# A change to a kernel

A Trainium2 kernel in raw Bass. Each change is traced through the code before it is run; then its result is given, and at the end why.

## The inputs

From the reference program:

~~~python
kernel_name = 'mk_xattn_ffn_d2_seqx_r4_5405a5'
~~~

The reference program's inputs, by name, type and shape:

~~~text
x: float32 [16, 100, 512]
ctx_512: float32 [16, 361, 128]
L0_xattn_Wq: float32 [2048, 512]
L0_xattn_w_kc_q: float32 [16, 128, 384]
L0_xattn_w_kc_kv: float32 [16, 128, 128]
L0_xattn_W_qr: float32 [16, 384, 64]
L0_xattn_W_kr: float32 [16, 128, 64]
L0_xattn_Wo: float32 [512, 2048]
L0_ffn_w_gate_up: float32 [4096, 512]
L0_ffn_w_proj: float32 [512, 2048]
L1_xattn_Wq: float32 [512, 512]
L1_xattn_Wkv_expand: float32 [1024, 128]
L1_xattn_Wout: float32 [512, 512]
L1_ffn_gate_weight: float32 [32, 512]
L1_ffn_gate_up_proj: float32 [32, 384, 512]
L1_ffn_down_proj: float32 [32, 512, 192]
L1_ffn_layer_alpha: float32 []
~~~

## The kernel

This version passes the check below. Parts that the changes do not touch are left out, as marked.

~~~python
from contextlib import ExitStack
import numpy as np
import concourse.bass as bass
from concourse import mybir
ALU = mybir.AluOpType
ACT = mybir.ActivationFunctionType
AX = mybir.AxisListType.X
F32 = mybir.dt.float32
F16 = mybir.dt.float16
BF16 = mybir.dt.bfloat16
P = 128
BATCH, SEQ, DIM = 16, 100, 512
TOK = BATCH * SEQ
KT = DIM // P
CB = 4
CH = CB * SEQ
NCH = BATCH // CB
KEYS, DC = 361, 128
KEYT = [128, 128, KEYS - 256]
HEADS, HK, DCQ, RD = 16, 128, 384, 64
# ... lines 21 to 23 left out
QG = 64
HD = DIM // HEADS
NEXP, INTER, TOPK, TAU = 32, 192, 8, 0.05
PAIRS = NEXP // 2
LN_EPS = 1e-5
RMS_EPS = float(np.finfo(np.float32).eps)
MASKED = -1e30
class Steps:
    def __init__(self, core, name, per=1, depth=0):
        self.sem, self.per, self.depth = core.sem(name), per, depth
    def start(self, engine):
        engine.sem_inc(self.sem, self.per * self.depth)
    def after(self, n, part=None):
        return n * self.per + self.depth * self.per + (self.per if part is None else part)
    def room(self, n):
        return n * self.per + self.per
class Slots:
    def __init__(self, core, name, slots, per, depth=0):
        self.of = [Steps(core, f"{name}{p}", per, depth) for p in range(slots)]
    def start(self, engine):
        for s in self.of:
            s.start(engine)
    def __getitem__(self, p):
        return self.of[p]
class Core:
    def __init__(self, nc, whole):
        self.nc, self.whole = nc, whole
    def sem(self, name):
        return self.whole.enter_context(self.nc.semaphore(name))
    def sb(self, ctx, name, shape, dt):
# ... lines 54 to 99 stand in the diff
        kv = core.sb(ctx, "kv_stage", [P, 2, 3, DC], F32)
# ... lines 101 to 214 stand in the diff
        kckv = core.sb(ctx, "kckv", [P, 2, DC], F32)
# ... lines 216 to 373 stand in the diff
    HP = HEADS // 2
    STEPS = CB * GROUPS
    TURNS = HP + 3 * STEPS + KT
    qr_sum, qr_hi = Steps(core, "qr_sum"), Steps(core, "qr_hi")
    qp_sum, qp_hi, qp_lo = Steps(core, "qp_sum"), Steps(core, "qp_hi"), Steps(core, "qp_lo")
    t_free = Steps(core, "turn_bank_taken", depth=2)
    kv_in = Slots(core, "kv_parts_in", 2, per=16)
    scored = Steps(core, "scored")
    peak = Steps(core, "score_peak")
    powered = Steps(core, "exp_done", per=2, depth=2)
    inverse, weighed = Steps(core, "denominator_inverse"), Steps(core, "probs_normal")
    p_turned, p_hi = Steps(core, "probs_turned", per=3), Steps(core, "probs_hi", per=3)
    pv, ctx_hi, ctx_lo = Steps(core, "pv_sum", depth=2 * GROUPS), Steps(core, "ctx_hi"), Steps(core, "ctx_lo", depth=1)
    o_sum, o_copied, o_turned = Steps(core, "o_sum"), Steps(core, "o_copied", depth=2), Steps(core, "o_turned")
    with ExitStack() as ctx:
# ... lines 389 to 394 left out
        small = core.sb(ctx, "sm0", [SEQ, 3, 3, 4], F32)
# ... lines 396 to 401 left out
        with nc.Block() as block:
            @block.sync
            def _(sp):
                with sp.Fori(0, BATCH // 2) as i:
                    for p in range(2):
# ... lines 407 to 409 left out
                        sp.dma_start(kvp[:, p].rearrange("p q j d -> p (q j d)"), core.kv_parts[b]
                                     ).then_inc(kv_in[p].sem, 16)
            @block.tensor
            def _(pe):
# ... lines 414 to 436 left out
                def scores(c, s, e):
                    bi, g = divmod(s, GROUPS)
                    if e == 0:
                        pe.wait_ge(kv_in[bi % 2].sem, kv_in[bi % 2].after(c * (CB // 2) + bi // 2))
# ... lines 441 to 449 left out
                def turn(c, s, u):
# ... lines 451 to 623 left out
def ternary_weights(core, w_dram):
    nc = core.nc
    D = 3
    w_in = Slots(core, "tern_in", D, per=16)
    rounded, spread = Steps(core, "tern_rounded", per=3, depth=D), Steps(core, "tern_spread")
    scaled, masked, made = Steps(core, "tern_scale"), Steps(core, "tern_mask"), Steps(core, "tern_magnitude", per=2)
    stepped, final = Steps(core, "tern_step"), Steps(core, "tern_final", depth=D)
    with ExitStack() as ctx:
# ... lines 632 to 638 left out
        ps = core.banks(ctx, "tern_ps", D)
        with nc.Block() as block:
            @block.sync
            def _(sp):
                with sp.Fori(0, UNITS // D) as i:
                    for p in range(D):
                        sp.wait_ge(rounded.sem, rounded.room(i * D + p))
                        sp.dma_start(w[:, p, :], w_dram[i * D + p]).then_inc(w_in[p].sem, 16)
# ... lines 647 to 658 left out
            def _(pe):
                with pe.Fori(0, UNITS // D) as i:
                    for p in range(D):
                        n = i * D + p
                        pe.wait_ge(rounded.sem, rounded.after(n, 2))
                        nc.tensor.matmul(ps[p][:, :], core.gsum[:, :], a[:, p, :], start=True, stop=True
                                         ).then_inc(spread.sem, 1)
# ... lines 666 to 719 left out
    made, lo = Steps(core, "hidden_product", depth=2), Steps(core, "hidden_lo", depth=2)
    summed, squared = Steps(core, "square_sum"), Steps(core, "squared", depth=2)
    sq_turned, inv = Steps(core, "square_rows"), Steps(core, "inverse_rms", per=6)
    rooted, sq_free = Steps(core, "rms_rooted"), Steps(core, "squares_free", depth=1)
# ... lines 724 to 733 left out
        g_ps = core.banks(ctx, "gate_ps", 2)
# ... lines 735 to 797 left out
                def high(c, t):
                    act.wait_ge(made.sem, made.after(c * HT + t))
                    nc.scalar.activation(hh[:, 0, t, :], hf[:, t % 2, :], ACT.Copy).then_inc(act_hi.sem, 1)
# ... lines 801 to 844 left out
                def low(c, t):
                    dve.wait_ge(act_hi.sem, act_hi.after(c * HT + t))
                    nc.vector.tensor_tensor(hh[:, 1, t, :], hf[:, t % 2, :], hh[:, 0, t, :], ALU.subtract
                                            ).then_inc(lo.sem, 1)
                def inverse(c):
                    k = [0]
                    def done(ins):
                        k[0] += 1
                        ins.then_inc(inv.sem, 1)
                        dve.wait_ge(inv.sem, inv.after(c, k[0]))
# ... lines 855 to 884 left out
    w_in, w_hi, w_lo = core.sem("w1_in"), core.sem("w1_hi"), core.sem("w1_lo")
# ... lines 886 to 891 left out
    turned, p_hi = Steps(core, "turned1", per=4), Steps(core, "p1_hi", per=4)
# ... lines 893 to 898 left out
        wq = core.sb(ctx, "w1_q", [P, 2, KT, DIM], F16)
        wo = core.sb(ctx, "w1_o", [P, 2, KT, DIM], F16)
        wkv = core.sb(ctx, "w1_kv", [P, 2, 2, DIM], F16)
        lat = core.sb(ctx, "lat", [P, 2, 2, CH], F16)
# ... lines 903 to 1057 left out
            def _(pool):
                with pool.Fori(0, NCH) as c:
                    for bi in range(CB):
                        pool.wait_ge(inverse.sem, inverse.after(c * CB + bi))
                        nc.gpsimd.tensor_tensor(pr[:, bi % 3], pr[:, bi % 3],
                                                sm[:, bi % 3, 2, :].unsqueeze(2).to_broadcast([SEQ, HEADS, SEQ]),
                                                ALU.mult).then_inc(weighed.sem, 1)
# ... lines 1065 to 1123 left out
    top, cut, turned, copied = core.sem("route_top"), core.sem("route_cut"), core.sem("route_turned"), core.sem("route_copied")
# ... lines 1125 to 1133 left out
        mx, den, total, best, empty, pick, first, norm = (per_tok[:, k, :] for k in range(8))
        cT = core.sb(ctx, "combine_T", [NEXP, TOK], F32)
        ps = core.banks(ctx, "logit_ps", 1)[0]
# ... lines 1137 to 1143 left out
            def _(sp):
                sp.dma_start(gf[:, :, :], t["gateT"].rearrange("(k p) e -> p k e", p=P)).then_inc(in_, 16)
                sp.dma_start(alpha[:, :], t["alpha"].to_broadcast([SEQ, 1])).then_inc(in_, 16)
                sp.wait_ge(copied, NCH)
                sp.dma_start(core.combine, cT[:, :]).then_inc(done_dma, 16)
                sp.wait_ge(done_dma, 16)
# ... lines 1150 to 1178 left out
                def done(ins):
                    n[0] += 1
                    ins.then_inc(chain, 1)
                    dve.wait_ge(chain, n[0])
# ... lines 1183 to 1228 left out
def experts(core, t):
    nc = core.nc
    SL, BODY = PAIRS * NCH, 2 * NCH
    w_in, c_in = Steps(core, "expert_in", per=32), Slots(core, "combine_in", 2, per=64)
# ... lines 1233 to 1235 left out
    made, h_hi, h_lo = Steps(core, "h2", depth=2), Steps(core, "h2_hi", depth=2), Steps(core, "h2_lo", depth=2)
    down, added = Steps(core, "down2", per=KT, depth=1), Steps(core, "added2", per=2, depth=1)
    cleared = core.sem("acc_cleared")
    with ExitStack() as ctx:
# ... lines 1240 to 1247 left out
        g_ps = core.banks(ctx, "g2_ps", 2)
# ... lines 1249 to 1262 left out
        with nc.Block() as block:
# ... lines 1264 to 1321 left out
            def _(act):
# ... lines 1323 to 1328 left out
                def high(i, l, u):
                    n, b = slot(i, l) * 3 + u, (l * 3 + u) % 2
                    act.wait_ge(made.sem, made.after(n))
                    nc.scalar.activation(hh[:, l % 2, 0, u, :], hf[:, b, :], ACT.Copy).then_inc(h_hi.sem, 1)
# ... lines 1333 to 1380 left out
            def _(dve):
# ... lines 1382 to 1384 left out
                def split_lo(q, wp, k, n):
                    f = slice(k * P, (k + 1) * P)
                    dve.wait_ge(w_hi.sem, w_hi.after(q, 2 * k + 1))
                    nc.vector.scalar_tensor_tensor(wg[:, wp, 1, k, :], stage_gu[:, k, :], W2, wg[:, wp, 0, k, :],
                                                   ALU.mult, ALU.subtract).then_inc(w_lo.sem, 1)
                    dve.wait_ge(w_hi.sem, w_hi.after(q, 2 * k + 2))
                    nc.vector.scalar_tensor_tensor(wd[:, wp, 1, :, f], stage_d[:, :, f], W2, wd[:, wp, 0, :, f],
                                                   ALU.mult, ALU.subtract).then_inc(w_lo.sem, 1)
                def product(i, l, u):
# ... lines 1394 to 1397 left out
                    nc.vector.scalar_tensor_tensor(hf[:, b, :], sg[:, b, :], 1.0 / W2, u_ps[b][:, 0:CH],
                                                   ALU.mult, ALU.mult).then_inc(made.sem, 1)
                def low(i, l, u):
                    n, b = slot(i, l) * 3 + u, (l * 3 + u) % 2
                    dve.wait_ge(h_hi.sem, h_hi.after(n))
                    nc.vector.tensor_tensor(hh[:, l % 2, 1, u, :], hf[:, b, :], hh[:, l % 2, 0, u, :], ALU.subtract
                                            ).then_inc(h_lo.sem, 1)
                def add(i, l):
                    ch = l % NCH
                    for m in range(0, KT, 2):
                        dve.wait_ge(down.sem, down.after(slot(i, l), m + 2))
                        acc = core.accT[:, m:m + 2, ch * CH:(ch + 1) * CH]
                        nc.vector.tensor_tensor(acc, d_ps[:, m:m + 2, 0:CH], acc, ALU.add).then_inc(added.sem, 1)
# ... lines 1411 to 1431 left out
def finish(core, out):
    nc = core.nc
    copied, turned = Steps(core, "end_copied"), Steps(core, "end_turned", depth=2)
# ... lines 1435 to 1437 left out
    with ExitStack() as ctx:
        cols = core.sb(ctx, "end_cols", [P, 2, KT, SEQ], F32)
        ps = core.banks(ctx, "end_ps", 2)
        with nc.Block() as block:
            @block.scalar
            def _(act):
                with act.Fori(0, BATCH // 2) as i:
                    for p in range(2):
                        b = i * 2 + p
                        act.wait_ge(turned.sem, turned.room(b))
                        nc.scalar.activation(cols[:, p], core.accT[:, :, bass.ds(b * SEQ, SEQ)], ACT.Copy
                                             ).then_inc(copied.sem, 1)
            @block.tensor
            def _(pe):
                turned.start(pe)
                with pe.Fori(0, BATCH // 2) as i:
                    for p in range(2):
# ... lines 1455 to 1460 left out
                        last.then_inc(turned.sem, 1)
            @block.vector
            def _(dve):
                added.start(dve)
                with dve.Fori(0, BATCH // 2) as i:
                    for p in range(2):
                        b = i * 2 + p
                        dve.wait_ge(turned.sem, turned.after(b))
# ... lines 1469 to 1480 left out
def rope_tables():
# ... lines 1482 to 1484 left out
    sin, cos = (np.repeat(fn(f), 2, axis=-1).astype(np.float32) for fn in (np.sin, np.cos))
# ... lines 1486 to 1488 left out
def build(nc, t, out):
    with ExitStack() as whole:
        core = Core(nc, whole)
        core.kv_parts = nc.dram_tensor("kv_parts", [BATCH, P, 4 * 3 * DC], F16, kind="Internal").ap()
        core.lat_parts = nc.dram_tensor("lat_parts", [P, 2, TOK], F16, kind="Internal").ap()
        core.combine = nc.dram_tensor("combine", [NEXP, TOK], F32, kind="Internal").ap()
        core.x_rows = core.sb(whole, "x_rows", [SEQ, BATCH, DIM], F32)
        core.hT_hi = core.sb(whole, "hT_hi", [P, KT, TOK], F16)
        core.hT_lo = core.sb(whole, "hT_lo", [P, KT, TOK], F16)
        core.ident = core.sb(whole, "ident", [P, P], F32)
        core.ident_b = core.sb(whole, "ident_b", [P, P], BF16)
        core.gsum = core.sb(whole, "gsum", [P, P], BF16)
# ... lines 1501 to 1510 stand in the diff
            core.N_hi = core.sb(layer, "N_hi", [P, HEADS, DIM], F16)
# ... lines 1512 to 1518 stand in the diff
            core.wt = core.sb(layer, "wt", [P, UNITS, DIM], BF16)
            ternary_weights(core, t["tern"])
            ffn0(core)
        layer_norm(core, "ln2")
        attention1(core, t)
        layer_norm(core, "ln3")
        core.accT = core.sb(whole, "accT", [P, KT, TOK], F32)
        route(core, t)
        experts(core, t)
        finish(core, out)
def laid_out(i):
    f = {k: np.asarray(v) for k, v in i.items()}
    cos, sin = rope_tables()
# ... lines 1532 to 1561 left out
~~~

## The check

Each version is built for the chip and then run in the instruction-level simulator with its race detector on. The run must end, and the outputs must be finite and agree with the reference within bounds. A version can fail by a data race, a semaphore race, a deadlock, NaN or inf, wrong values, a read of memory that it has not written, or a refusal by the build. The simulator fills memory that was never written with NaN and refuses most reads of bytes that still belong to an earlier tile.

## Change 1, to the kernel above

~~~diff
--- before.py
+++ after.py
@@ -54,46 +54,146 @@
         return ctx.enter_context(self.nc.sbuf_tensor(name, shape, dt))
     def banks(self, ctx, name, n, dt=F32):
         return [ctx.enter_context(self.nc.psum_tensor(f"{name}{i}", [P, 512], dt)) for i in range(n)]
-def constants(core, tabs):
+def constants(core, pool):
+    nc, made = core.nc, core.made
+    n = [0]
+    def alone(ins):
+        n[0] += 1
+        ins.then_inc(made, 1)
+        pool.wait_ge(made, n[0])
+    def identity():
+        alone(nc.gpsimd.memset(core.ident[:, :], 0.0))
+        alone(nc.gpsimd.affine_select(out=core.ident[:, :], in_=core.ident[:, :], compare_op=ALU.not_equal,
+                                      fill=1.0, base=0, pattern=[[-1, P]], channel_multiplier=1))
+        assert n[0] == IDENT_MADE
+    def others():
+        alone(nc.gpsimd.memset(core.unseen[:, :, :], 0.0))
+        alone(nc.gpsimd.memset(core.ones[:, :], 1.0))
+        alone(nc.gpsimd.memset(core.gsum[:, :], 0.0))
+        for e in range(NEXP):
+            alone(nc.gpsimd.memset(core.descend[:, e:e + 1], float(NEXP - e)))
+        alone(nc.gpsimd.affine_select(out=core.unseen[:, :, :], in_=core.unseen[:, :, :], compare_op=ALU.is_ge,
+                                      fill=1.0, base=0, pattern=[[0, 4], [-1, SEQ]], channel_multiplier=1))
+        alone(nc.gpsimd.tensor_scalar(core.causal[:, :, :], core.unseen[:, :, :], MASKED, None, ALU.mult))
+        for g in range(P // QG):
+            alone(nc.gpsimd.memset(core.gsum[g * QG:(g + 1) * QG, g * QG:(g + 1) * QG], 1.0))
+        alone(nc.gpsimd.tensor_copy(core.ident_b[:, :], core.ident[:, :]))
+    return identity, others
+IDENT_MADE = 2
+C_SCALE, KR_SCALE, N_SCALE = 256.0, 16.0, 16.0
+QR_DOWN = 16.0
+QP_DOWN = C_SCALE / QR_DOWN * KR_SCALE
+class LayerNorm:
+    def __init__(self, core, ctx, tag, group, banks=2):
+        self.core, self.group, self.nb = core, group, banks
+        self.stat, self.small = Steps(core, f"{tag}_stats", per=group), Steps(core, f"{tag}_small", per=12)
+        self.rooted, self.normed = Steps(core, f"{tag}_rooted"), Steps(core, f"{tag}_normed")
+        self.turned, self.hi = Steps(core, f"{tag}_turned", depth=2), Steps(core, f"{tag}_hi")
+        self.lo = Steps(core, f"{tag}_lo", depth=banks)
+        self.st = core.sb(ctx, f"{tag}_st", [SEQ, group, 6], F32)
+        self.t = core.sb(ctx, f"{tag}_t", [SEQ, 10, group], F32)
+        self.h = core.sb(ctx, f"{tag}_h", [SEQ, 2, DIM], F32)
+        self.ps = core.banks(ctx, f"{tag}_ps", banks)
+    def cols(self, ap, b):
+        return ap[:, :, bass.ds(b * SEQ, SEQ)]
+    def sums(self, p):
+        return self.ps[p % self.nb][:, 0:KT * SEQ].rearrange("p (k s) -> p k s", k=KT)
+    def statistics(self, dve, g):
+        nc, st = self.core.nc, self.st
+        mean_sum, diff, m2, mean, d2, var, std, r0, q, rstd = (self.t[:, k, :] for k in range(10))
+        steps = [0]
+        def done(ins):
+            steps[0] += 1
+            ins.then_inc(self.small.sem, 1)
+            dve.wait_ge(self.small.sem, self.small.after(g, steps[0]))
+        for j in range(self.group):
+            row = self.core.x_rows[:, bass.ds(g * self.group + j, 1), :].rearrange("p b f -> p (b f)")
+            nc.vector.bn_stats(st[:, j, :], row).then_inc(self.stat.sem, 1)
+        dve.wait_ge(self.stat.sem, self.stat.after(g))
+        done(nc.vector.tensor_tensor(mean_sum, st[:, :, 1], st[:, :, 4], ALU.add))
+        done(nc.vector.tensor_tensor(diff, st[:, :, 1], st[:, :, 4], ALU.subtract))
+        done(nc.vector.tensor_tensor(m2, st[:, :, 2], st[:, :, 5], ALU.add))
+        done(nc.vector.tensor_scalar(mean, mean_sum, 0.5, None, ALU.mult))
+        done(nc.vector.tensor_tensor(d2, diff, diff, ALU.mult))
+        done(nc.vector.scalar_tensor_tensor(var, d2, DIM / 4.0, m2, ALU.mult, ALU.add))
+        done(nc.vector.tensor_scalar(var, var, 1.0 / DIM, LN_EPS, ALU.mult, ALU.add))
+        dve.wait_ge(self.rooted.sem, self.rooted.after(g))
+        done(nc.vector.reciprocal(r0, std))
+        done(nc.vector.tensor_tensor(q, r0, r0, ALU.mult))
+        done(nc.vector.tensor_tensor(q, q, var, ALU.mult))
+        done(nc.vector.tensor_scalar(q, q, -0.5, 1.5, ALU.mult, ALU.add))
+        done(nc.vector.tensor_tensor(rstd, r0, q, ALU.mult))
+    def root(self, act, g):
+        act.wait_ge(self.small.sem, self.small.after(g, 7))
+        self.core.nc.scalar.activation(self.t[:, 6, :], self.t[:, 5, :], ACT.Sqrt).then_inc(self.rooted.sem, 1)
+    def norm(self, dve, b, p, j):
+        dve.wait_ge(self.turned.sem, self.turned.room(b))
+        row = self.core.x_rows[:, bass.ds(b, 1), :].rearrange("p b f -> p (b f)")
+        self.core.nc.vector.tensor_scalar(self.h[:, p, :], row, self.t[:, 3, bass.ds(j, 1)],
+                                          self.t[:, 9, bass.ds(j, 1)], ALU.subtract, ALU.mult
+                                          ).then_inc(self.normed.sem, 1)
+    def turn(self, pe, b, p):
+        pe.wait_ge(self.normed.sem, self.normed.after(b))
+        pe.wait_ge(self.lo.sem, self.lo.room(b))
+        for k in range(KT):
+            last = self.core.nc.tensor.transpose(self.ps[p % self.nb][:, k * SEQ:(k + 1) * SEQ],
+                                                 self.h[:, p, k * P:(k + 1) * P], self.core.ident[0:SEQ, 0:SEQ])
+        last.then_inc(self.turned.sem, 1)
+    def high(self, act, b, p):
+        act.wait_ge(self.turned.sem, self.turned.after(b))
+        self.core.nc.scalar.activation(self.cols(self.core.hT_hi, b), self.sums(p), ACT.Copy).then_inc(self.hi.sem, 1)
+    def low(self, dve, b, p):
+        dve.wait_ge(self.hi.sem, self.hi.after(b))
+        self.core.nc.vector.tensor_tensor(self.cols(self.core.hT_lo, b), self.sums(p), self.cols(self.core.hT_hi, b),
+                                          ALU.subtract).then_inc(self.lo.sem, 1)
+    def start_pe(self, pe):
+        self.turned.start(pe)
+    def start_dve(self, dve):
+        self.lo.start(dve)
+def layer_norm(core, tag):
+    with ExitStack() as ctx:
+        ln = LayerNorm(core, ctx, tag, BATCH)
+        with core.nc.Block() as block:
+            @block.vector
+            def _(dve):
+                ln.start_dve(dve)
+                ln.statistics(dve, 0)
+                ln.norm(dve, 0, 0, 0)
+                with dve.Fori(0, BATCH // 2 - 1) as i:
+                    ln.norm(dve, i * 2 + 1, 1, i * 2 + 1)
+                    ln.low(dve, i * 2, 0)
+                    ln.norm(dve, i * 2 + 2, 0, i * 2 + 2)
+                    ln.low(dve, i * 2 + 1, 1)
+                ln.norm(dve, BATCH - 1, 1, BATCH - 1)
+                ln.low(dve, BATCH - 2, 0)
+                ln.low(dve, BATCH - 1, 1)
+            @block.tensor
+            def _(pe):
+                ln.start_pe(pe)
+                with pe.Fori(0, BATCH // 2) as i:
+                    for p in range(2):
+                        ln.turn(pe, i * 2 + p, p)
+            @block.scalar
+            def _(act):
+                ln.root(act, 0)
+                with act.Fori(0, BATCH // 2) as i:
+                    for p in range(2):
+                        ln.high(act, i * 2 + p, p)
+def prepare(core, w):
     nc = core.nc
-    made, loaded = core.sem("const_made"), core.sem("x_loaded")
-    with nc.Block() as block:
-        @block.sync
-        def _(sp):
-            sp.dma_start(core.x_rows[:, :, :], tabs["x"].rearrange("b s d -> s b d")).then_inc(loaded, 16)
-            sp.wait_ge(loaded, 16)
-        @block.gpsimd
-        def _(pool):
-            n = [0]
-            def alone(ins):
-                n[0] += 1
-                ins.then_inc(made, 1)
-                pool.wait_ge(made, n[0])
-            alone(nc.gpsimd.memset(core.ident[:, :], 0.0))
-            alone(nc.gpsimd.memset(core.unseen[:, :, :], 0.0))
-            alone(nc.gpsimd.memset(core.ones[:, :], 1.0))
-            alone(nc.gpsimd.memset(core.gsum[:, :], 0.0))
-            for e in range(NEXP):
-                alone(nc.gpsimd.memset(core.descend[:, e:e + 1], float(NEXP - e)))
-            alone(nc.gpsimd.affine_select(out=core.ident[:, :], in_=core.ident[:, :], compare_op=ALU.not_equal,
-                                          fill=1.0, base=0, pattern=[[-1, P]], channel_multiplier=1))
-            alone(nc.gpsimd.affine_select(out=core.unseen[:, :, :], in_=core.unseen[:, :, :], compare_op=ALU.is_ge,
-                                          fill=1.0, base=0, pattern=[[0, 4], [-1, SEQ]], channel_multiplier=1))
-            alone(nc.gpsimd.tensor_scalar(core.causal[:, :, :], core.unseen[:, :, :], MASKED, None, ALU.mult))
-            for g in range(P // QG):
-                alone(nc.gpsimd.memset(core.gsum[g * QG:(g + 1) * QG, g * QG:(g + 1) * QG], 1.0))
-            alone(nc.gpsimd.tensor_copy(core.ident_b[:, :], core.ident[:, :]))
-def prepare_context(core, ctx_dram, rope_cos, rope_sin):
-    nc = core.nc
-    tab_in, clear = core.sem("rope_tables_in"), core.sem("kv_pad_clear")
+    assert BATCH == HEADS
+    DQT = DCQ // P
+    x_in, tab_in, clear, kr_in = (core.sem(n) for n in ("x_in", "rope_tables_in", "kv_pad_clear", "kr_in"))
+    kr_hi, kr_lo = core.sem("kr_hi_done"), core.sem("kr_lo_done")
     kv_in = Slots(core, "kv_in", 2, per=32)
-    prod = Steps(core, "rope_products", per=3, depth=2)
-    roped = Steps(core, "kv_roped")
-    lat_turned = Steps(core, "latent_turned", depth=2)
-    turned = Steps(core, "kv_turned", depth=2)
-    hi = Steps(core, "kv_hi", per=3)
-    lo = Steps(core, "kv_lo", per=3, depth=2)
+    prod, roped = Steps(core, "rope_products", per=3, depth=2), Steps(core, "kv_roped")
+    lat_turned, turned = Steps(core, "latent_turned", depth=2), Steps(core, "kv_turned", depth=2)
+    hi, lo = Steps(core, "kv_hi", per=3), Steps(core, "kv_lo", per=3, depth=2)
     saved = Slots(core, "kv_saved", 2, per=32, depth=1)
+    w_in = Slots(core, "head_weights_in", 2, per=80)
+    g_sum, g_copied = Steps(core, "g_sum"), Steps(core, "g_copied")
+    n_sum, c_sum = Steps(core, "n_sum", depth=2), Steps(core, "c_sum", depth=2)
+    f_hi, f_lo = Steps(core, "fuse_hi", per=2), Steps(core, "fuse_lo", per=2, depth=2)
     with ExitStack() as ctx:
         cos = core.sb(ctx, "rope_cos", [P, 3, DC], F32)
         sin = core.sb(ctx, "rope_sin", [P, 3, DC], F32)
@@ -101,114 +201,8 @@
         a = core.sb(ctx, "rope_a", [P, 2, 3, DC], F32)
         s = core.sb(ctx, "rope_s", [P, 2, 3, DC], F32)
         r = core.sb(ctx, "kv_rope", [P, 2, 3, DC], F32)
-        cols = core.banks(ctx, "kv_cols_ps", 2)
-        lat = core.banks(ctx, "lat_ps", 2)
         parts = core.sb(ctx, "kv_parts_sb", [P, 2, 4, 3, DC], F16)
         lat_parts = core.sb(ctx, "lat_parts_sb", [P, 2, 2, SEQ], F16)
-        def sums(p):
-            return cols[p][:, 0:3 * P].rearrange("p (j d) -> p j d", j=3)
-        with nc.Block() as block:
-            @block.sync
-            def _(sp):
-                saved.start(sp)
-                sp.dma_start(cos[:, :, :], rope_cos.rearrange("(j p) d -> p j d", p=P)).then_inc(tab_in, 16)
-                sp.dma_start(sin[:, :, :], rope_sin.rearrange("(j p) d -> p j d", p=P)).then_inc(tab_in, 16)
-                sp.wait_ge(clear, 1)
-                def load(b, p):
-                    sp.wait_ge(lat_turned.sem, lat_turned.room(b))
-                    sp.wait_ge(prod.sem, prod.room(b))
-                    sp.dma_start(kv[:, p, 0:2, :], ctx_dram[b, 0:2 * P, :].rearrange("(j p) d -> p j d", p=P)
-                                 ).then_inc(kv_in[p].sem, 16)
-                    sp.dma_start(kv[0:KEYT[2], p, 2, :], ctx_dram[b, 2 * P:KEYS, :]).then_inc(kv_in[p].sem, 16)
-                def save(b, p):
-                    sp.wait_ge(lo.sem, lo.after(b))
-                    sp.dma_start(core.kv_parts[b], parts[:, p].rearrange("p q j d -> p (q j d)")
-                                 ).then_inc(saved[p].sem, 16)
-                    sp.dma_start(core.lat_parts[:, :, bass.ds(b * SEQ, SEQ)], lat_parts[:, p]).then_inc(saved[p].sem, 16)
-                load(0, 0)
-                load(1, 1)
-                with sp.Fori(0, BATCH // 2 - 1) as i:
-                    for p in range(2):
-                        save(i * 2 + p, p)
-                        load(i * 2 + p + 2, p)
-                save(BATCH - 2, 0)
-                save(BATCH - 1, 1)
-                for p in range(2):
-                    sp.wait_ge(saved[p].sem, saved[p].after(BATCH // 2 - 1))
-            @block.gpsimd
-            def _(pool):
-                nc.gpsimd.memset(kv[:, :, 2, :], 0.0).then_inc(clear, 1)
-                prod.start(pool)
-                pool.wait_ge(tab_in, 32)
-                h = DC // 2
-                with pool.Fori(0, BATCH // 2) as i:
-                    for p in range(2):
-                        b = i * 2 + p
-                        pool.wait_ge(kv_in[p].sem, kv_in[p].after(i))
-                        nc.gpsimd.tensor_tensor(a[:, p], kv[:, p], cos[:, :, :], ALU.mult).then_inc(prod.sem, 1)
-                        nc.gpsimd.tensor_tensor(s[:, p, :, 0:h], kv[:, p, :, h:DC], sin[:, :, 0:h],
-                                                ALU.mult).then_inc(prod.sem, 1)
-                        nc.gpsimd.tensor_tensor(s[:, p, :, h:DC], kv[:, p, :, 0:h], sin[:, :, h:DC],
-                                                ALU.mult).then_inc(prod.sem, 1)
-                        pool.wait_ge(prod.sem, prod.after(b))
-                        pool.wait_ge(turned.sem, turned.room(b))
-                        pool.wait_ge(lo.sem, lo.room(b))
-                        nc.gpsimd.tensor_tensor(r[:, p], a[:, p], s[:, p], ALU.add).then_inc(roped.sem, 1)
-                        pool.wait_ge(roped.sem, roped.after(b))
-            @block.tensor
-            def _(pe):
-                lat_turned.start(pe)
-                turned.start(pe)
-                with pe.Fori(0, BATCH // 2) as i:
-                    for p in range(2):
-                        b = i * 2 + p
-                        pe.wait_ge(kv_in[p].sem, kv_in[p].after(i))
-                        pe.wait_ge(lo.sem, lo.room(b))
-                        nc.tensor.transpose(lat[p][:, 0:SEQ], kv[0:SEQ, p, 0, :], core.ident[0:SEQ, 0:SEQ]
-                                            ).then_inc(lat_turned.sem, 1)
-                        pe.wait_ge(roped.sem, roped.after(b))
-                        for j in range(3):
-                            last = nc.tensor.transpose(cols[p][:, j * P:(j + 1) * P], r[:, p, j, :], core.ident[:, :])
-                        last.then_inc(turned.sem, 1)
-            @block.scalar
-            def _(act):
-                with act.Fori(0, BATCH // 2) as i:
-                    for p in range(2):
-                        b = i * 2 + p
-                        act.wait_ge(lat_turned.sem, lat_turned.after(b))
-                        act.wait_ge(saved[p].sem, saved[p].room(i))
-                        nc.scalar.activation(lat_parts[:, p, 0, :], lat[p][:, 0:SEQ], ACT.Copy).then_inc(hi.sem, 1)
-                        act.wait_ge(roped.sem, roped.after(b))
-                        nc.scalar.activation(parts[:, p, 0], r[:, p], ACT.Copy).then_inc(hi.sem, 1)
-                        act.wait_ge(turned.sem, turned.after(b))
-                        nc.scalar.activation(parts[:, p, 2], sums(p), ACT.Copy).then_inc(hi.sem, 1)
-            @block.vector
-            def _(dve):
-                lo.start(dve)
-                with dve.Fori(0, BATCH // 2) as i:
-                    for p in range(2):
-                        b = i * 2 + p
-                        dve.wait_ge(hi.sem, hi.after(b, 1))
-                        nc.vector.tensor_tensor(lat_parts[:, p, 1, :], lat[p][:, 0:SEQ], lat_parts[:, p, 0, :],
-                                                ALU.subtract).then_inc(lo.sem, 1)
-                        dve.wait_ge(hi.sem, hi.after(b, 2))
-                        nc.vector.tensor_tensor(parts[:, p, 1], r[:, p], parts[:, p, 0], ALU.subtract
-                                                ).then_inc(lo.sem, 1)
-                        dve.wait_ge(hi.sem, hi.after(b, 3))
-                        nc.vector.tensor_tensor(parts[:, p, 3], sums(p), parts[:, p, 2], ALU.subtract
-                                                ).then_inc(lo.sem, 1)
-C_SCALE, KR_SCALE, N_SCALE = 256.0, 16.0, 16.0
-QR_DOWN = 16.0
-QP_DOWN = C_SCALE / QR_DOWN * KR_SCALE
-def fuse_weights(core, w):
-    nc = core.nc
-    w_in, kr_in = Slots(core, "head_weights_in", 2, per=80), core.sem("kr_in")
-    g_sum, g_copied = Steps(core, "g_sum"), Steps(core, "g_copied")
-    n_sum, c_sum = Steps(core, "n_sum", depth=2), Steps(core, "c_sum", depth=2)
-    hi, lo = Steps(core, "fuse_hi", per=2), Steps(core, "fuse_lo", per=2, depth=2)
-    kr_hi, kr_lo = core.sem("kr_hi_done"), core.sem("kr_lo_done")
-    DQT = DCQ // P
-    with ExitStack() as ctx:
         kcq = core.sb(ctx, "kcq", [P, 2, DQT, HK], F32)
         wqr = core.sb(ctx, "wqr", [P, 2, DQT, RD], F32)
         wq = core.sb(ctx, "wq", [P, 2, DIM], F32)
@@ -216,158 +210,189 @@
         wo = core.sb(ctx, "wo", [P, 2, DIM], F32)
         g = core.sb(ctx, "g", [P, 2, RD], F32)
         kr = core.sb(ctx, "kr", [P, HEADS // 2, DC], F32)
-        g_ps = core.banks(ctx, "g_ps", 2)
-        c_ps = core.banks(ctx, "c_ps", 2)
+        ln = LayerNorm(core, ctx, "ln0", BATCH)
+        kv_ps = core.banks(ctx, "kv_cols_ps", 2)
+        gc_ps = core.banks(ctx, "gc_ps", 2)
         n_ps = core.banks(ctx, "n_ps", 2)
+        def key_cols(p):
+            return kv_ps[p][:, 0:3 * P].rearrange("p (j d) -> p j d", j=3)
+        def lat_cols(p):
+            return kv_ps[p][:, 3 * P:3 * P + SEQ]
         def c_sums(p):
-            return c_ps[p][:, 0:KT * RD].rearrange("p (t r) -> p t r", t=KT)
+            return gc_ps[p][:, 0:KT * RD].rearrange("p (t r) -> p t r", t=KT)
+        def g_sums(p):
+            return gc_ps[p][:, KT * RD:KT * RD + RD]
         with nc.Block() as block:
             @block.sync
             def _(sp):
+                def load_context(b, p):
+                    sp.wait_ge(lat_turned.sem, lat_turned.room(b))
+                    sp.wait_ge(prod.sem, prod.room(b))
+                    sp.dma_start(kv[:, p, 0:2, :], w["ctx"][b, 0:2 * P, :].rearrange("(j p) d -> p j d", p=P)
+                                 ).then_inc(kv_in[p].sem, 16)
+                    sp.dma_start(kv[0:KEYT[2], p, 2, :], w["ctx"][b, 2 * P:KEYS, :]).then_inc(kv_in[p].sem, 16)
+                def save_context(b, p):
+                    sp.wait_ge(lo.sem, lo.after(b))
+                    sp.dma_start(core.kv_parts[b], parts[:, p].rearrange("p q j d -> p (q j d)")
+                                 ).then_inc(saved[p].sem, 16)
+                    sp.dma_start(core.lat_parts[:, :, bass.ds(b * SEQ, SEQ)], lat_parts[:, p]).then_inc(saved[p].sem, 16)
+                def load_head(h, p):
+                    sp.wait_ge(n_sum.sem, n_sum.room(h))
+                    sp.wait_ge(c_sum.sem, c_sum.room(h))
+                    sp.dma_start(kcq[:, p], w["kcqT"][h].rearrange("(j p) k -> p j k", p=P)).then_inc(w_in[p].sem, 16)
+                    sp.dma_start(wqr[:, p], w["W_qr"][h].rearrange("(j p) r -> p j r", p=P)).then_inc(w_in[p].sem, 16)
+                    sp.dma_start(wq[:, p], w["Wq"][h]).then_inc(w_in[p].sem, 16)
+                    sp.dma_start(kckv[:, p], w["kckv"][h]).then_inc(w_in[p].sem, 16)
+                    sp.dma_start(wo[:, p], w["WoT"][h]).then_inc(w_in[p].sem, 16)
+                saved.start(sp)
+                sp.wait_ge(clear, 1)
+                load_context(0, 0)
+                sp.dma_start(cos[:, :, :], w["cos"].rearrange("(j p) d -> p j d", p=P)).then_inc(tab_in, 16)
+                sp.dma_start(sin[:, :, :], w["sin"].rearrange("(j p) d -> p j d", p=P)).then_inc(tab_in, 16)
+                load_head(0, 0)
+                sp.dma_start(core.x_rows[:, :, :], w["x"].rearrange("b s d -> s b d")).then_inc(x_in, 16)
+                load_context(1, 1)
+                load_head(1, 1)
                 sp.dma_start(kr[:, :, :], w["krT"]).then_inc(kr_in, 16)
-                with sp.Fori(0, HEADS // 2) as i:
+                with sp.Fori(0, BATCH // 2 - 1) as i:
                     for p in range(2):
-                        h = i * 2 + p
-                        sp.wait_ge(n_sum.sem, n_sum.room(h))
-                        sp.wait_ge(c_sum.sem, c_sum.room(h))
-                        sp.dma_start(kcq[:, p], w["kcqT"][h].rearrange("(j p) k -> p j k", p=P)).then_inc(w_in[p].sem, 16)
-                        sp.dma_start(wqr[:, p], w["W_qr"][h].rearrange("(j p) r -> p j r", p=P)).then_inc(w_in[p].sem, 16)
-                        sp.dma_start(wq[:, p], w["Wq"][h]).then_inc(w_in[p].sem, 16)
-                        sp.dma_start(kckv[:, p], w["kckv"][h]).then_inc(w_in[p].sem, 16)
-                        sp.dma_start(wo[:, p], w["WoT"][h]).then_inc(w_in[p].sem, 16)
+                        b = i * 2 + p
+                        save_context(b, p)
+                        load_context(b + 2, p)
+                        load_head(b + 2, p)
+                save_context(BATCH - 2, 0)
+                save_context(BATCH - 1, 1)
+                for p in range(2):
+                    sp.wait_ge(saved[p].sem, saved[p].after(BATCH // 2 - 1))
+            @block.gpsimd
+            def _(pool):
+                identity, others = constants(core, pool)
+                nc.gpsimd.memset(kv[:, :, 2, :], 0.0).then_inc(clear, 1)
+                pool.wait_ge(clear, 1)
+                identity()
+                prod.start(pool)
+                pool.wait_ge(tab_in, 32)
+                half = DC // 2
+                with pool.Fori(0, BATCH // 2) as i:
+                    for p in range(2):
+                        b = i * 2 + p
+                        pool.wait_ge(kv_in[p].sem, kv_in[p].after(i))
+                        nc.gpsimd.tensor_tensor(a[:, p], kv[:, p], cos[:, :, :], ALU.mult).then_inc(prod.sem, 1)
+                        nc.gpsimd.tensor_tensor(s[:, p, :, 0:half], kv[:, p, :, half:DC], sin[:, :, 0:half],
+                                                ALU.mult).then_inc(prod.sem, 1)
+                        nc.gpsimd.tensor_tensor(s[:, p, :, half:DC], kv[:, p, :, 0:half], sin[:, :, half:DC],
+                                                ALU.mult).then_inc(prod.sem, 1)
+                        pool.wait_ge(prod.sem, prod.after(b))
+                        pool.wait_ge(turned.sem, turned.room(b))
+                        pool.wait_ge(lo.sem, lo.room(b))
+                        nc.gpsimd.tensor_tensor(r[:, p], a[:, p], s[:, p], ALU.add).then_inc(roped.sem, 1)
+                        pool.wait_ge(roped.sem, roped.after(b))
+                others()
             @block.tensor
             def _(pe):
-                n_sum.start(pe)
-                c_sum.start(pe)
-                with pe.Fori(0, HEADS // 2) as i:
+                def turn_latent(i, b, p):
+                    pe.wait_ge(kv_in[p].sem, kv_in[p].after(i))
+                    pe.wait_ge(lo.sem, lo.room(b))
+                    nc.tensor.transpose(lat_cols(p), kv[0:SEQ, p, 0, :], core.ident[0:SEQ, 0:SEQ]
+                                        ).then_inc(lat_turned.sem, 1)
+                def turn_keys(b, p):
+                    pe.wait_ge(roped.sem, roped.after(b))
+                    for j in range(3):
+                        last = nc.tensor.transpose(kv_ps[p][:, j * P:(j + 1) * P], r[:, p, j, :], core.ident[:, :])
+                    last.then_inc(turned.sem, 1)
+                def inner(i, h, p):
+                    pe.wait_ge(w_in[p].sem, w_in[p].after(i))
+                    pe.wait_ge(f_lo.sem, f_lo.room(h))
+                    for j in range(DQT):
+                        last = nc.tensor.matmul(g_sums(p), kcq[:, p, j, :], wqr[:, p, j, :],
+                                                start=(j == 0), stop=(j == DQT - 1))
+                    last.then_inc(g_sum.sem, 1)
+                    nc.tensor.matmul(n_ps[p][:, :], kckv[:, p, :], wo[:, p, :], start=True, stop=True
+                                     ).then_inc(n_sum.sem, 1)
+                def outer(h, p):
+                    pe.wait_ge(g_copied.sem, g_copied.after(h))
+                    for t in range(KT):
+                        last = nc.tensor.matmul(gc_ps[p][:, t * RD:(t + 1) * RD], wq[:, p, t * P:(t + 1) * P],
+                                                g[:, p, :], start=True, stop=True)
+                    last.then_inc(c_sum.sem, 1)
+                for ring in (lat_turned, turned, n_sum, c_sum):
+                    ring.start(pe)
+                ln.start_pe(pe)
+                pe.wait_ge(core.made, IDENT_MADE)
+                with pe.Fori(0, BATCH // 2) as i:
                     for p in range(2):
-                        h = i * 2 + p
-                        pe.wait_ge(w_in[p].sem, w_in[p].after(i))
-                        pe.wait_ge(lo.sem, lo.room(h))
-                        for j in range(DQT):
-                            last = nc.tensor.matmul(g_ps[p][:, 0:RD], kcq[:, p, j, :], wqr[:, p, j, :],
-                                                    start=(j == 0), stop=(j == DQT - 1))
-                        last.then_inc(g_sum.sem, 1)
-                        nc.tensor.matmul(n_ps[p][:, :], kckv[:, p, :], wo[:, p, :], start=True, stop=True
-                                         ).then_inc(n_sum.sem, 1)
-                        pe.wait_ge(g_copied.sem, g_copied.after(h))
-                        for t in range(KT):
-                            last = nc.tensor.matmul(c_ps[p][:, t * RD:(t + 1) * RD], wq[:, p, t * P:(t + 1) * P],
-                                                    g[:, p, :], start=True, stop=True)
-                        last.then_inc(c_sum.sem, 1)
+                        n = i * 2 + p
+                        turn_latent(i, n, p)
+                        turn_keys(n, p)
+                        inner(i, n, p)
+                        ln.turn(pe, n, p)
+                        outer(n, p)
             @block.scalar
             def _(act):
+                def context_hi(i, b, p):
+                    act.wait_ge(saved[p].sem, saved[p].room(i))
+                    act.wait_ge(roped.sem, roped.after(b))
+                    nc.scalar.activation(parts[:, p, 0], r[:, p], ACT.Copy).then_inc(hi.sem, 1)
+                    act.wait_ge(turned.sem, turned.after(b))
+                    nc.scalar.activation(lat_parts[:, p, 0, :], lat_cols(p), ACT.Copy).then_inc(hi.sem, 1)
+                    nc.scalar.activation(parts[:, p, 2], key_cols(p), ACT.Copy).then_inc(hi.sem, 1)
+                def inner_hi(h, p):
+                    act.wait_ge(g_sum.sem, g_sum.after(h))
+                    act.wait_ge(c_sum.sem, c_sum.room(h))
+                    nc.scalar.activation(g[:, p, :], g_sums(p), ACT.Copy).then_inc(g_copied.sem, 1)
+                    act.wait_ge(n_sum.sem, n_sum.after(h))
+                    nc.scalar.activation(core.N_hi[:, h, :], n_ps[p][:, :], ACT.Copy, scale=N_SCALE
+                                         ).then_inc(f_hi.sem, 1)
+                def outer_hi(h, p):
+                    act.wait_ge(c_sum.sem, c_sum.after(h))
+                    nc.scalar.activation(core.C_hi[:, :, bass.ds(h * RD, RD)], c_sums(p), ACT.Copy, scale=C_SCALE
+                                         ).then_inc(f_hi.sem, 1)
+                ln.root(act, 0)
                 act.wait_ge(kr_in, 16)
                 nc.scalar.activation(core.kr_hi[:, :, :], kr[:, :, :], ACT.Copy, scale=KR_SCALE).then_inc(kr_hi, 1)
-                with act.Fori(0, HEADS // 2) as i:
+                with act.Fori(0, BATCH // 2) as i:
                     for p in range(2):
-                        h = i * 2 + p
-                        act.wait_ge(g_sum.sem, g_sum.after(h))
-                        act.wait_ge(c_sum.sem, c_sum.room(h))
-                        nc.scalar.activation(g[:, p, :], g_ps[p][:, 0:RD], ACT.Copy).then_inc(g_copied.sem, 1)
-                        act.wait_ge(n_sum.sem, n_sum.after(h))
-                        nc.scalar.activation(core.N_hi[:, h, :], n_ps[p][:, :], ACT.Copy, scale=N_SCALE
-                                             ).then_inc(hi.sem, 1)
-                        act.wait_ge(c_sum.sem, c_sum.after(h))
-                        nc.scalar.activation(core.C_hi[:, :, bass.ds(h * RD, RD)], c_sums(p), ACT.Copy, scale=C_SCALE
-                                             ).then_inc(hi.sem, 1)
+                        n = i * 2 + p
+                        context_hi(i, n, p)
+                        inner_hi(n, p)
+                        ln.high(act, n, p)
+                        outer_hi(n, p)
             @block.vector
             def _(dve):
+                def context_lo(b, p):
+                    dve.wait_ge(hi.sem, hi.after(b, 1))
+                    nc.vector.tensor_tensor(parts[:, p, 1], r[:, p], parts[:, p, 0], ALU.subtract
+                                            ).then_inc(lo.sem, 1)
+                    dve.wait_ge(hi.sem, hi.after(b, 3))
+                    nc.vector.tensor_tensor(lat_parts[:, p, 1, :], lat_cols(p), lat_parts[:, p, 0, :],
+                                            ALU.subtract).then_inc(lo.sem, 1)
+                    nc.vector.tensor_tensor(parts[:, p, 3], key_cols(p), parts[:, p, 2], ALU.subtract
+                                            ).then_inc(lo.sem, 1)
+                def inner_lo(h, p):
+                    dve.wait_ge(f_hi.sem, f_hi.after(h, 1))
+                    nc.vector.scalar_tensor_tensor(core.N_lo[:, h, :], n_ps[p][:, :], N_SCALE, core.N_hi[:, h, :],
+                                                   ALU.mult, ALU.subtract).then_inc(f_lo.sem, 1)
+                def outer_lo(h, p):
+                    dve.wait_ge(f_hi.sem, f_hi.after(h, 2))
+                    nc.vector.scalar_tensor_tensor(core.C_lo[:, :, bass.ds(h * RD, RD)], c_sums(p), C_SCALE,
+                                                   core.C_hi[:, :, bass.ds(h * RD, RD)], ALU.mult, ALU.subtract
+                                                   ).then_inc(f_lo.sem, 1)
                 lo.start(dve)
+                f_lo.start(dve)
+                ln.start_dve(dve)
+                dve.wait_ge(x_in, 16)
+                ln.statistics(dve, 0)
                 dve.wait_ge(kr_hi, 1)
                 nc.vector.scalar_tensor_tensor(core.kr_lo[:, :, :], kr[:, :, :], KR_SCALE, core.kr_hi[:, :, :],
                                                ALU.mult, ALU.subtract).then_inc(kr_lo, 1)
-                with dve.Fori(0, HEADS // 2) as i:
+                with dve.Fori(0, BATCH // 2) as i:
                     for p in range(2):
-                        h = i * 2 + p
-                        dve.wait_ge(hi.sem, hi.after(h, 1))
-                        nc.vector.scalar_tensor_tensor(core.N_lo[:, h, :], n_ps[p][:, :], N_SCALE, core.N_hi[:, h, :],
-                                                       ALU.mult, ALU.subtract).then_inc(lo.sem, 1)
-                        dve.wait_ge(hi.sem, hi.after(h, 2))
-                        nc.vector.scalar_tensor_tensor(core.C_lo[:, :, bass.ds(h * RD, RD)], c_sums(p), C_SCALE,
-                                                       core.C_hi[:, :, bass.ds(h * RD, RD)], ALU.mult, ALU.subtract
-                                                       ).then_inc(lo.sem, 1)
-def layer_norm(core, tag):
-    nc = core.nc
-    stat, small, rooted = core.sem(f"{tag}_stats"), core.sem(f"{tag}_small"), core.sem(f"{tag}_rooted")
-    normed = Steps(core, f"{tag}_normed")
-    turned = Steps(core, f"{tag}_turned", depth=2)
-    hi = Steps(core, f"{tag}_hi")
-    lo = Steps(core, f"{tag}_lo", depth=2)
-    x = core.x_rows
-    with ExitStack() as ctx:
-        st = core.sb(ctx, f"{tag}_st", [SEQ, BATCH, 6], F32)
-        t = core.sb(ctx, f"{tag}_t", [SEQ, 10, BATCH], F32)
-        h = core.sb(ctx, f"{tag}_h", [SEQ, 2, DIM], F32)
-        ps = core.banks(ctx, f"{tag}_ps", 2)
-        mean_sum, diff, m2, mean, d2, var, std, r0, q, rstd = (t[:, k, :] for k in range(10))
-        def cols(ap, b):
-            return ap[:, :, bass.ds(b * SEQ, SEQ)]
-        def sums(p):
-            return ps[p][:, 0:KT * SEQ].rearrange("p (k s) -> p k s", k=KT)
-        with nc.Block() as block:
-            @block.vector
-            def _(dve):
-                steps = [0]
-                def done(ins):
-                    steps[0] += 1
-                    ins.then_inc(small, 1)
-                    dve.wait_ge(small, steps[0])
-                lo.start(dve)
-                with dve.Fori(0, BATCH) as b:
-                    nc.vector.bn_stats(st[:, b, :], x[:, b, :]).then_inc(stat, 1)
-                dve.wait_ge(stat, BATCH)
-                done(nc.vector.tensor_tensor(mean_sum, st[:, :, 1], st[:, :, 4], ALU.add))
-                done(nc.vector.tensor_tensor(diff, st[:, :, 1], st[:, :, 4], ALU.subtract))
-                done(nc.vector.tensor_tensor(m2, st[:, :, 2], st[:, :, 5], ALU.add))
-                done(nc.vector.tensor_scalar(mean, mean_sum, 0.5, None, ALU.mult))
-                done(nc.vector.tensor_tensor(d2, diff, diff, ALU.mult))
-                done(nc.vector.scalar_tensor_tensor(var, d2, DIM / 4.0, m2, ALU.mult, ALU.add))
-                done(nc.vector.tensor_scalar(var, var, 1.0 / DIM, LN_EPS, ALU.mult, ALU.add))
-                dve.wait_ge(rooted, 1)
-                done(nc.vector.reciprocal(r0, std))
-                done(nc.vector.tensor_tensor(q, r0, r0, ALU.mult))
-                done(nc.vector.tensor_tensor(q, q, var, ALU.mult))
-                done(nc.vector.tensor_scalar(q, q, -0.5, 1.5, ALU.mult, ALU.add))
-                done(nc.vector.tensor_tensor(rstd, r0, q, ALU.mult))
-                def norm(b, p):
-                    dve.wait_ge(turned.sem, turned.room(b))
-                    nc.vector.tensor_scalar(h[:, p, :], x[:, b, :], t[:, 3, bass.ds(b, 1)], t[:, 9, bass.ds(b, 1)],
-                                            ALU.subtract, ALU.mult).then_inc(normed.sem, 1)
-                def low(b, p):
-                    dve.wait_ge(hi.sem, hi.after(b))
-                    nc.vector.tensor_tensor(cols(core.hT_lo, b), sums(p), cols(core.hT_hi, b), ALU.subtract
-                                            ).then_inc(lo.sem, 1)
-                norm(0, 0)
-                with dve.Fori(0, BATCH // 2 - 1) as i:
-                    norm(i * 2 + 1, 1)
-                    low(i * 2, 0)
-                    norm(i * 2 + 2, 0)
-                    low(i * 2 + 1, 1)
-                norm(BATCH - 1, 1)
-                low(BATCH - 2, 0)
-                low(BATCH - 1, 1)
-            @block.tensor
-            def _(pe):
-                turned.start(pe)
-                with pe.Fori(0, BATCH // 2) as i:
-                    for p in range(2):
-                        b = i * 2 + p
-                        pe.wait_ge(normed.sem, normed.after(b))
-                        pe.wait_ge(lo.sem, lo.room(b))
-                        for k in range(KT):
-                            last = nc.tensor.transpose(ps[p][:, k * SEQ:(k + 1) * SEQ], h[:, p, k * P:(k + 1) * P],
-                                                       core.ident[0:SEQ, 0:SEQ])
-                        last.then_inc(turned.sem, 1)
-            @block.scalar
-            def _(act):
-                act.wait_ge(small, 7)
-                nc.scalar.activation(std, var, ACT.Sqrt).then_inc(rooted, 1)
-                with act.Fori(0, BATCH // 2) as i:
-                    for p in range(2):
-                        b = i * 2 + p
-                        act.wait_ge(turned.sem, turned.after(b))
-                        nc.scalar.activation(cols(core.hT_hi, b), sums(p), ACT.Copy).then_inc(hi.sem, 1)
+                        n = i * 2 + p
+                        ln.norm(dve, n, p, n)
+                        context_lo(n, p)
+                        inner_lo(n, p)
+                        ln.low(dve, n, p)
+                        outer_lo(n, p)
 def attention0(core):
     nc = core.nc
     x, hT_hi, hT_lo = core.x_rows, core.hT_hi, core.hT_lo
@@ -1501,10 +1526,8 @@
         core.unseen = core.sb(whole, "unseen", [SEQ, 4, SEQ], BF16)
         core.causal = core.sb(whole, "causal", [SEQ, 4, SEQ], BF16)
         core.ones = core.sb(whole, "ones", [P, 1], F32)
+        core.made = core.sem("const_made")
         core.descend = core.sb(whole, "descend", [SEQ, NEXP], F32)
-        constants(core, t)
-        prepare_context(core, t["ctx"], t["cos"], t["sin"])
-        layer_norm(core, "ln0")
         with ExitStack() as layer:
             core.C_hi = core.sb(layer, "C_hi", [P, KT, HEADS * RD], F16)
             core.C_lo = core.sb(layer, "C_lo", [P, KT, HEADS * RD], F16)
@@ -1512,7 +1535,7 @@
             core.N_lo = core.sb(layer, "N_lo", [P, HEADS, DIM], F16)
             core.kr_hi = core.sb(layer, "kr_hi", [P, HEADS // 2, DC], F16)
             core.kr_lo = core.sb(layer, "kr_lo", [P, HEADS // 2, DC], F16)
-            fuse_weights(core, t)
+            prepare(core, t)
             attention0(core)
         layer_norm(core, "ln1")
         with ExitStack() as layer:
~~~

### Trace

1. Hunks in order.
- `constants` becomes two closures, `identity` and `others`, counting on `core.made`.
- `LayerNorm` replaces the body of `layer_norm`: semaphores stats, small, rooted, normed, turned, hi, lo; buffers `st`, `t`, `h`; two banks.
- `prepare` merges constants, context preparation, weight fusing and ln0 into one Block, with banks `ln0_ps`, `kv_cols_ps`, `gc_ps`, `n_ps` (two each). `lat_cols` now shares a bank with `key_cols`, and `g_sums` shares one with `c_sums`.
- `build` adds `core.made` and calls `prepare` inside `layer`.

2. Space. PSUM: 2+2+2+2 = 8 banks of [P, 512] F32, exactly the eight that exist. `lat_cols` is columns 384 to 484 and `g_sums` 256 to 320, both below 512. SBUF per partition: the whole-kernel tensors are x_rows 32768, hT 25600 and about 2.8 KB of constants, so 61 KB. The layer holds C 16384, N 32768, kr 4096, so 53 KB. The merged block holds about 46 KB. The total near 160 KB is well under the roughly 208 KiB usable.

3. Is the identity ready when PE uses it? Pool runs `memset` then `affine_select`, each through `alone`, so `made` is 2 and the assert holds. PE has `pe.wait_ge(core.made, IDENT_MADE)` before its loop. `others()` continues n from 3 and writes none of `ident`; `tensor_copy` to `ident_b` only reads it. `unseen`, `causal`, `gsum`, `ones`, `descend` have no reader in this Block.

4. Start-up, looking for a cycle. SP first waits `clear` at 1 (Pool's first instruction), then `load_context(0, 0)` waits lat_turned.room(0)=1 and prod.room(0)=3. PE starts lat_turned at 2 before its `made` wait; Pool starts prod at 6 after `identity()`, before `tab_in`. `load_head(0,0)` needs n_sum and c_sum at 1; PE started both at 2. The x load, `load_context(1, 1)` (rooms 2 and 6), `load_head(1, 1)` (2) and kr load follow with no wait on ACT or DVE. DVE: `x_in` 16, statistics, then `kr_hi`. ACT: `ln.root` waits small 7, then kr_in 16. DVE needs `rooted` between steps 7 and 8, and ACT supplies it before it waits on kr. No cycle.

5. Statistics counts. `stat` per 16: after(0)=16, from sixteen `bn_stats`. `done` runs 7 times, then 5, giving 12 = per. `root` waits after(0,7)=7, after both writes of `var`; DVE waits rooted 1 before `reciprocal`. Each result is waited on before its use, as needed, since the Trainium skill on VectorE says a DRAIN does not make a same-engine read-after-write safe. `norm` follows the wait on 12.

6. Trip n=0. DVE `norm(0)` waits turned.room(0)=1 against the start of 2. PE: `turn_latent` waits kv_in[0] 32 and lo.room(0)=3 (start 6); `turn_keys` waits roped 1; `inner` waits w_in[0] 80 and f_lo 2 (start 4); `ln.turn` waits normed 1 and ln lo 1 (start 2); `outer` waits g_copied 1. ACT: saved[0] 32 from the start, roped 1, turned 3, g_sum 1, c_sum 1, n_sum 3, ln turned 3, c_sum 3. DVE: hi 1, hi 3, f_hi 1, ln hi 1, f_hi 2. Each engine visits context, inner, norm, outer in the same sequence, so nothing waits on a later stage.

7. Middle trip n=5 (i=2, p=1). `load_context(5,1)` came after `save_context(3,1)`, which waited lo.after(3)=9+6+3=18. Its lat_turned.room(5)=6 = 2+4 turns, so turn 3 is finished; prod.room(5)=18 = 6+12, products of 3 finished. `load_head(5,1)` waits c_sum 6 = 2+4, so `outer(3)` is complete. That needs ACT inner_hi(3), which needs context_hi(3) with saved[1].room(1)=64, the save of batch 1 already issued. ACT at n=5 waits saved[1].room(2)=96 = 32+64. Last trip n=15: SP has issued load(15) at i=6; it then saves 14 and 15 and waits saved.after(7)=7*32+32+32=288 = 32+8*32. All close.

8. `hi` was reordered: now parts 0, latent, keys. Does each DVE wait match? `hi.after(b, 1)` guards `parts[:, p, 0]`, the first increment; `hi.after(b, 3)` guards both the latent and the keys. ACT dropped the `lat_turned.after` wait. It reads `lat_cols` after `turned.after(b)`, carried by a later transpose on PE; the Trainium skill on TensorE says matmuls complete in program order, so the latent transpose is complete too.

9. Shared bank `kv_ps[p]`. PE writes latent then keys; nobody reads until `turned`. ACT reads both; DVE reads only after hi 3, so ACT is finished with the bank. PE's next write at b+2 waits lo.room(b+2)=3b+9 = 6+3(b+1), all DVE work of b. Transposes accumulate nothing, so clearing each other's written-bits does no harm.

10. Shared bank `gc_ps[p]`. The three g matmuls run consecutively with start only at j=0. The next PE writes go to `n_ps` and `ln0_ps`. The c matmuls, each start=True, would clear g's bits, and would collide with ACT's read of g: is that ordered? `pe.wait_ge(g_copied.sem, g_copied.after(h))` follows ACT's copy, and g accumulates no more. ACT reads c after c_sum, DVE after f_hi 2, and PE's next `inner` waits f_lo.room(h+2)=2h+6 = 4+2(h+1), including `outer_lo(h)`. `n_ps` is covered by the same wait; ACT and DVE reads are ordered by f_hi.

11. SBUF reuse. `r[:, p]`: Pool waits turned.room and lo.room; ACT's read precedes hi, hence lo. `g[:, p]`: `c_sum.room(h)` = h+1 means outer(h-2) is done. `parts` and `lat_parts`: saved.room precedes ACT's writes, and DVE follows ACT. `ln.h[:, p]`: turned.room(n)=n+1 = 2+(n-1). `a` and `s`: roped.after precedes their rewriting. The kv pad memset precedes the loads through `clear`, and Pool waits on it itself.

12. DMA ends. x_in is awaited by DVE, tab_in by Pool, every kv_in by Pool and PE, kr_in by ACT, every w_in by PE, and saved by SP, so nothing is in flight at Block end. No Slots semaphore gets a second load's increments before its readers have passed, since the next load waits on those readers. `tab_in` and `x_in` are met only at full totals.

13. Operands: GpSimd touches SBUF only; each DVE instruction has one PSUM tensor input; matmul shapes are unchanged. `bass.ds` with an integer or an expression, then `rearrange` of a size-1 axis, yields [SEQ, DIM]. `w` has the keys x, cos, sin and ctx that `t` supplied.

14. `layer_norm` for ln1 to ln3 keeps the old order: norm 0, then norm 2i+1, low 2i, norm 2i+2, low 2i+1, with the same depths. Bodies of later phases are left out but the change does not touch them.

15. Weighing: no count or ordering failed. The riskiest new access is `g_sums` sharing a bank with `c_sums`, closed by the `g_copied` wait in `outer` and by `f_lo.room(h)` in `inner`. The forecast is a pass, with some doubt left for builder limits not visible here.

Verdict before the run: it passes the check (chance of passing: 86 in 100).

### Result

The version passed the check.

## Why change 1 passed

A near version failed with a data race:

~~~text
PsumBankConflict: PSUM bank conflict (core 0): Activation READ(kv_cols_ps0) and the earlier PE WRITE(kv_cols_ps0) both use PSUM bank 2, partitions 0-31, and nothing orders them: the earlier instruction is PE instruction #4 and engine Activation is only synchronized with PE instructions through #1.
Prior Instruction I-386 :  PE Matmult out=[dt.float32@kv_cols_ps0_set+256:[[512, 128], [1, 128]]] in=[dt.float32@ident_set:[[128, 128], [1, 128]], dt.float32@kv_rope_set+256:[[768, 128], [1, 128]]] start_tensor_calc=True stop_tensor_calc=True is_transpose=True tile_size=(128, 128) tile_position=(0, 0)  update:S[kv_turned]++1
[cut]
~~~

From that version to this one:

~~~diff
--- before.py
+++ after.py
@@ -331,10 +331,9 @@
             def _(act):
                 def context_hi(i, b, p):
-                    act.wait_ge(lat_turned.sem, lat_turned.after(b))
                     act.wait_ge(saved[p].sem, saved[p].room(i))
-                    nc.scalar.activation(lat_parts[:, p, 0, :], lat_cols(p), ACT.Copy).then_inc(hi.sem, 1)
                     act.wait_ge(roped.sem, roped.after(b))
                     nc.scalar.activation(parts[:, p, 0], r[:, p], ACT.Copy).then_inc(hi.sem, 1)
                     act.wait_ge(turned.sem, turned.after(b))
+                    nc.scalar.activation(lat_parts[:, p, 0, :], lat_cols(p), ACT.Copy).then_inc(hi.sem, 1)
                     nc.scalar.activation(parts[:, p, 2], key_cols(p), ACT.Copy).then_inc(hi.sem, 1)
                 def inner_hi(h, p):
@@ -363,10 +362,9 @@
                 def context_lo(b, p):
                     dve.wait_ge(hi.sem, hi.after(b, 1))
-                    nc.vector.tensor_tensor(lat_parts[:, p, 1, :], lat_cols(p), lat_parts[:, p, 0, :],
-                                            ALU.subtract).then_inc(lo.sem, 1)
-                    dve.wait_ge(hi.sem, hi.after(b, 2))
                     nc.vector.tensor_tensor(parts[:, p, 1], r[:, p], parts[:, p, 0], ALU.subtract
                                             ).then_inc(lo.sem, 1)
                     dve.wait_ge(hi.sem, hi.after(b, 3))
+                    nc.vector.tensor_tensor(lat_parts[:, p, 1, :], lat_cols(p), lat_parts[:, p, 0, :],
+                                            ALU.subtract).then_inc(lo.sem, 1)
                     nc.vector.tensor_tensor(parts[:, p, 3], key_cols(p), parts[:, p, 2], ALU.subtract
                                             ).then_inc(lo.sem, 1)
~~~

The place where the near version broke is one of the newly shared banks: `lat_cols(p)` and `key_cols(p)` are columns 384 to 484 and 0 to 384 of `kv_ps[p]`. Disjoint columns do not help. The Trainium skill on PSUM says two engines must not use one bank and quadrant at once.

PE writes the latent transpose, then three key transposes, and only the last increments `turned`. Here ACT runs `act.wait_ge(turned.sem, turned.after(b))` before its first read of the bank. DVE reads it only after `hi.after(b, 3)`, when both ACT reads are done. PE's next write to that bank waits `lo.room(b)`: at b+2 this is 3b+9 = 6+3(b+1), all DVE work of batch b.

The near version read `lat_cols(p)` after `lat_turned.after(b)` and the `saved` wait, without waiting for `turned`. Its message shows Activation reading `kv_cols_ps0`, synchronized with PE only through #1, against PE #4, which writes at `kv_cols_ps0_set+256`, the j=2 key transpose. Its DVE latent subtraction, after `hi.after(b, 1)`, was likely exposed too; the message does not name it. Moving both reads behind `turned` loses no ordering: the TensorE page has matmuls complete in program order, so the latent transpose is done as well. The pass itself settles nothing about the chip.

The trace in hindsight. Steps 8 and 9 decided it: the latent read sits behind `turned`, and DVE waits for the third `hi`. The other counts hold on recount.
Step 3, "have no reader in this Block", is false for `unseen`: Pool's own `affine_select` and `tensor_scalar` read it, ordered by `alone`.
Step 6, "Each engine visits context, inner, norm, outer in the same sequence", is false: DVE runs `ln.norm` first, then context, inner, `ln.low`, outer, and Pool and SP have only some stages.
Step 13, "each DVE instruction has one PSUM tensor input", is false: the statistics, `ln.norm` and `parts[:, p, 1]` have none; at most one is right.
The result settles the doubt over builder limits for this build.

To carry over. When two results are packed into one PSUM bank, check that each reader on another engine waits for the last TensorE write to that bank, not just for the columns it reads, or that the later TensorE write waits for that read, as `outer` does with `g_copied`.
